# A change to a kernel

A Trainium2 kernel in Tile for eight cores. Each change is traced through the code before it is run; then its result is given, and at the end why.

## The reference

~~~python
import numpy as np
import jax
import jax.numpy as jnp
def _softmax(x, axis=-1):
    return jax.nn.softmax(x, axis=axis)
def _gelu(x):
    return jax.nn.gelu(x, approximate=True)
def _silu(x):
    return jax.nn.silu(x)
def _sigmoid(x):
    return jax.nn.sigmoid(x)
def _layernorm(x, axis=-1, eps=1e-05):
    m = jnp.mean(x, axis=axis, keepdims=True)
    v = jnp.var(x, axis=axis, keepdims=True)
    return (x - m) / jnp.sqrt(v + eps)
def _scatter_add(tgt, idx, src, axis=0):
    return tgt.at[idx].add(src)
def _segment_sum(src, seg, n):
    return jax.ops.segment_sum(src, seg, n)
kernel_name = 'mk_recurrent_d1_jaxref_r8_442af5'
def setup_float32(seed: int=0):
    np.random.seed(seed)
    _w = jnp.asarray
    def _L0_attn_setup():
        import jax, jax.numpy as jnp
        import numpy as np
        B, T, D = (1, 256, 512)
        H, G = (32, 8)
        HD = D // H
        REP = H // G
        KV_DIM = 2 * HD * G
        key = jax.random.key(0)
        k0, k1, k2, k3 = jax.random.split(key, 4)
        x = jax.random.normal(k0, (B, T, D), dtype=jnp.float32)
        Wq = jax.random.normal(k1, (D, D), dtype=jnp.float32) * 0.02
        Wkv = jax.random.normal(k2, (D, KV_DIM), dtype=jnp.float32) * 0.02
        Wo = jax.random.normal(k3, (D, D), dtype=jnp.float32) * 0.02
        bo = jnp.zeros((D,), dtype=jnp.float32)
        return {'x': x, 'Wq': Wq, 'Wkv': Wkv, 'Wo': Wo, 'bo': bo}
    _L0_attn_in = _L0_attn_setup()
    def _L0_ffn_setup():
        import jax, jax.numpy as jnp
        import numpy as np
        D_MODEL = 512
        D_HIDDEN = 1376
        RANK = 16
        BATCH, SEQ = (2, 256)
        def _matmul_lora(x, w, a, b, scale=1.0):
            out = jnp.einsum('bsd,hd->bsh', x, w)
            out = out + jnp.einsum('bsr,hr->bsh', jnp.einsum('bsd,rd->bsr', x, a), b) * scale
            return out
        key = jax.random.key(0)
        ks = jax.random.split(key, 10)
        s = 0.02
        return {'x': jax.random.normal(ks[0], (BATCH, SEQ, D_MODEL), jnp.float32), 'gate_w': jax.random.normal(ks[1], (D_HIDDEN, D_MODEL), jnp.float32) * s, 'up_w': jax.random.normal(ks[2], (D_HIDDEN, D_MODEL), jnp.float32) * s, 'down_w': jax.random.normal(ks[3], (D_MODEL, D_HIDDEN), jnp.float32) * s, 'gate_a': jax.random.normal(ks[4], (RANK, D_MODEL), jnp.float32) * s, 'gate_b': jax.random.normal(ks[5], (D_HIDDEN, RANK), jnp.float32) * s, 'up_a': jax.random.normal(ks[6], (RANK, D_MODEL), jnp.float32) * s, 'up_b': jax.random.normal(ks[7], (D_HIDDEN, RANK), jnp.float32) * s, 'down_a': jax.random.normal(ks[8], (RANK, D_HIDDEN), jnp.float32) * s, 'down_b': jax.random.normal(ks[9], (D_MODEL, RANK), jnp.float32) * s}
    _L0_ffn_in = _L0_ffn_setup()
    _d = {'L0_attn_x': _L0_attn_in['x'], 'L0_attn_Wq': _L0_attn_in['Wq'], 'L0_attn_Wkv': _L0_attn_in['Wkv'], 'L0_attn_Wo': _L0_attn_in['Wo'], 'L0_attn_bo': _L0_attn_in['bo'], 'L0_ffn_gate_w': _L0_ffn_in['gate_w'], 'L0_ffn_up_w': _L0_ffn_in['up_w'], 'L0_ffn_down_w': _L0_ffn_in['down_w'], 'L0_ffn_gate_a': _L0_ffn_in['gate_a'], 'L0_ffn_gate_b': _L0_ffn_in['gate_b'], 'L0_ffn_up_a': _L0_ffn_in['up_a'], 'L0_ffn_up_b': _L0_ffn_in['up_b'], 'L0_ffn_down_a': _L0_ffn_in['down_a'], 'L0_ffn_down_b': _L0_ffn_in['down_b']}
    _x0 = _d['L0_attn_x']
    _d['L0_attn_x'] = jax.random.normal(jax.random.fold_in(jax.random.key(0), 1), (2, 1024, 512), dtype=_x0.dtype)
    del _x0
    return _d
def reference_float32(L0_attn_x, L0_attn_Wq, L0_attn_Wkv, L0_attn_Wo, L0_attn_bo, L0_ffn_gate_w, L0_ffn_up_w, L0_ffn_down_w, L0_ffn_gate_a, L0_ffn_gate_b, L0_ffn_up_a, L0_ffn_up_b, L0_ffn_down_a, L0_ffn_down_b):
    def _L0_attn_ref(x, Wq, Wkv, Wo, bo):
        import jax, jax.numpy as jnp
        import numpy as np
        B, T, D = (1, 256, 512)
        H, G = (32, 8)
        HD = D // H
        REP = H // G
        KV_DIM = 2 * HD * G
        b, t, d = x.shape
        q = jnp.dot(x, Wq).reshape(b, t, H, HD).transpose(0, 2, 1, 3)
        kv = jnp.dot(x, Wkv).reshape(b, t, G, 2, HD).transpose(2, 3, 0, 1, 4)
        k, v = (kv[:, 0], kv[:, 1])
        k = jnp.broadcast_to(k[:, :, None], (G, b, REP, t, HD)).reshape(b, H, t, HD)
        v = jnp.broadcast_to(v[:, :, None], (G, b, REP, t, HD)).reshape(b, H, t, HD)
        scores = jnp.einsum('bhqd,bhkd->bhqk', q, k)
        causal = jnp.triu(jnp.ones((t, t), dtype=bool), 1)
        scores = jnp.where(causal[None, None], -jnp.inf, scores)
        weights = jax.nn.softmax(scores * (1.0 / HD ** 0.5), axis=-1)
        ctx = jnp.einsum('bhqk,bhkd->bhqd', weights, v)
        ctx = ctx.transpose(0, 2, 1, 3).reshape(b, t, d)
        return jnp.dot(ctx, Wo) + bo
    def _L0_ffn_ref(x, gate_w, up_w, down_w, gate_a, gate_b, up_a, up_b, down_a, down_b):
        import jax, jax.numpy as jnp
        import numpy as np
        D_MODEL = 512
        D_HIDDEN = 1376
        RANK = 16
        BATCH, SEQ = (2, 256)
        def _matmul_lora(x, w, a, b, scale=1.0):
            out = jnp.einsum('bsd,hd->bsh', x, w)
            out = out + jnp.einsum('bsr,hr->bsh', jnp.einsum('bsd,rd->bsr', x, a), b) * scale
            return out
        gate = _matmul_lora(x, gate_w, gate_a, gate_b)
        up = _matmul_lora(x, up_w, up_a, up_b)
        hidden = jax.nn.silu(gate) * up
        out = _matmul_lora(hidden, down_w, down_a, down_b)
        return out
    x = L0_attn_x
    xn = _layernorm(x, axis=-1)
    s = _L0_attn_ref(xn, L0_attn_Wq, L0_attn_Wkv, L0_attn_Wo, L0_attn_bo)
    g = _silu(_L0_ffn_ref(xn, L0_ffn_gate_w, L0_ffn_up_w, L0_ffn_down_w, L0_ffn_gate_a, L0_ffn_gate_b, L0_ffn_up_a, L0_ffn_up_b, L0_ffn_down_a, L0_ffn_down_b))
    x = x + s * g
    return x
_drawn_inputs = setup_float32
def setup_float32(seed=0):
    import zlib
    import numpy as np
    out = dict(_drawn_inputs(seed))
    spreads = {'L0_attn_bo': (0.0, 0.8)}
    factors = {'L0_attn_Wq': 8.0,
     'L0_attn_Wkv': 8.0,
     'L0_attn_Wo': 8.0,
     'L0_ffn_gate_w': 8.0,
     'L0_ffn_up_w': 8.0,
     'L0_ffn_down_w': 8.0,
     'L0_ffn_gate_a': 8.0,
     'L0_ffn_gate_b': 8.0,
     'L0_ffn_up_a': 8.0,
     'L0_ffn_up_b': 8.0,
     'L0_ffn_down_a': 8.0,
     'L0_ffn_down_b': 8.0}
    for name, (base, spread) in spreads.items():
        noise = np.random.default_rng([zlib.crc32(name.encode()), seed]).standard_normal(out[name].shape)
        drawn = base * np.exp(spread * noise) if base else spread * noise
        out[name] = jnp.asarray(drawn.astype(out[name].dtype))
    for name, factor in factors.items():
        out[name] = (out[name] * factor).astype(out[name].dtype)
    return out
def setup_inputs():
    return {k: jnp.asarray(v).astype(jnp.bfloat16) for k, v in setup_float32(0).items()}
def reference(**inputs):
    out = reference_float32(**{k: v.astype(jnp.float32) for k, v in inputs.items()})
    return jax.tree.map(lambda v: v.astype(jnp.bfloat16), out)
~~~

## The kernel

This version passes the check below. Parts that the changes do not touch are left out, as marked.

~~~python
from contextlib import ExitStack
import concourse.bass as bass
import concourse.tile as tile
from concourse import mybir
BF = mybir.dt.bfloat16
F16 = mybir.dt.float16
F32 = mybir.dt.float32
ALU = mybir.AluOpType
ACTF = mybir.ActivationFunctionType
AX = mybir.AxisListType
PSUM = bass.MemoryType.PSUM
D = 512
HID = 1376
SH = HID // 8
RANK = 16
NT = 11
# ... lines 17 to 23 stand in the diff
def hw(t):
    return 128 if t < 10 else HID - 1280
def kernel(tc: tile.TileContext, ins: dict, outs: list) -> None:
    nc = tc.nc
    ins = {k: v[:] for k, v in ins.items()}
    x = ins["L0_attn_x"]
    out = outs[0][:]
    pid = nc.partition_id()
    c = pid % 4
    b = pid // 4
    with (
        tc.tile_pool(name="const", bufs=1) as cp,
        tc.tile_pool(name="work", bufs=2) as wp,
        tc.tile_pool(name="pp", bufs=8) as pp,
        tc.tile_pool(name="ps_s", bufs=3, space=PSUM) as ps_s,
        tc.tile_pool(name="ps_a", bufs=1, space=PSUM) as ps_a,
        tc.tile_pool(name="ps_m", bufs=1, space=PSUM) as ps_m,
        tc.manual_schedule(),
    ):
        ve, ac, gp, pe = nc.vector, nc.scalar, nc.gpsimd, nc.tensor
        xown = cp.tile([128, 2, 512], BF, name="xown")
        xv = x.rearrange("b (t i f) d -> b f i t d", t=2, i=128, f=4)
        nc.sync.dma_start(out=xown[:, 0, :], in_=xv[bass.ds(b, 1), bass.ds(c, 1), :, 0, :])
        ac.dma_start(out=xown[:, 1, :], in_=xv[bass.ds(b, 1), bass.ds(c, 1), :, 1, :])
        wkv = cp.tile([128, 4, 256], BF, name="wkv")
        nc.sync.dma_start(out=wkv[:], in_=ins["L0_attn_Wkv"].rearrange("(k p) n -> p k n", p=128))
        wq = cp.tile([128, 4, 512], BF, name="wq")
        gub = cp.tile([86, 2, 2, 16], BF, name="gub")
        gua = cp.tile([112, 2, 2, 512], BF, name="gua")
        dwa = cp.tile([80, HID], BF, name="dwa")
        db = cp.tile([64, 16], BF, name="db")
        ones_f = cp.tile([128, 128], F32, name="ones_f")
# ... lines 56 to 69 stand in the diff
        nc.sync.dma_start(out=db[:], in_=ins["L0_ffn_down_b"][bass.ds(pid * 64, 64), :])
        for f in range(2):
            for r0, r1, src in (
                (0, 64, ins["L0_ffn_down_w"][bass.ds(pid * 64, 64), :]),
                (64, 80, ins["L0_ffn_down_a"]),
            ):
                nc.sync.dma_start(
                    out=dwa[r0:r1, f * 688 : f * 688 + 688].rearrange("p (r s) -> p r s", r=8),
                    in_=src.rearrange("p (r f s) -> f p r s", r=8, f=2)[f],
                )
        ident_f = cp.tile([128, 128], F32, name="ident_f")
        id16 = cp.tile([128, 128], F16, name="id16")
        idb = cp.tile([128, 128], BF, name="idb")
        rgu = cp.tile([112, 2, 2, 86], BF, name="rgu")
        rdn = cp.tile([80, 64], BF, name="rdn")
# ... lines 85 to 94 stand in the diff
        )
        for g in range(4):
            gp.iota(
# ... lines 98 to 103 stand in the diff
                allow_small_or_imprecise_dtypes=True,
            )
        ve.memset(rgu[64:96, :, :, :], 0.0)
        wkvv = wkv[:].rearrange("p k (h g a e) -> p k h g a e", h=2, g=4, a=2)
        wk2 = cp.tile([128, 4, 4, 2, 16], BF, name="wk2")
        wv2 = cp.tile([128, 4, 2, 4, 16], BF, name="wv2")
        wq2 = cp.tile([128, 4, 4, 4, 2, 16], BF, name="wq2")
        wqv = wq[:].rearrange("p k (g h r e) -> p k h r g e", g=4, h=2, r=4)
        vaug = cp.tile([128, 2, 8, 4, 32], F16, name="vaug")
        vz = vaug[:].rearrange("p b j g e -> p (b j g) e")
        gp.memset(vz[:, :, 16:32], 0.0)
        gp.memset(vz[:, :, 16:17], 1.0)
        tab = cp.tile([128, 2, 5], F32, name="tab")
        sel = cp.tile([128, 2, 5], F32, name="sel")
        m4 = cp.tile([128, 4, 32], BF, name="m4")
        mask = cp.tile([128, 32], BF, name="mask")
        selv = cp.tile([128, 64], F16, name="selv")
        own, nown, e16, qb, qm = ([sel[:, h, i : i + 1] for h in range(2)] for i in range(5))
        half = (b, 1 - b)
        xnT = cp.tile([128, 4, 256], F16, name="xnT")
        kT = [[cp.tile([128, 4, 128], F16, name=f"kT{h}{q}") for q in range(2)] for h in range(2)]
# ... lines 125 to 136 stand in the diff
                pe.matmul(pz[:], zz[:, 0:128], zz[:], start=True, stop=True)
        def place_wq():
            for h in range(2):
                for rep in range(4):
                    ve.tensor_copy(wq2[:, :, rep, :, bass.ds(half[h], 1), :].squeeze(3), wqv[:, :, h, rep])
        send = cp.tile([128, SBW], BF, name="send")
        wgu = cp.tile([128, 8, 2, 8, 86], BF, name="wgu")
        wdn = cp.tile([128, 8, NT, 64], BF, name="wdn")
        wguf = wgu[:].rearrange("p a f r s -> p a (f r s)")
        def prep_bt():
            pb = ps_s.tile([128, 4, 86], F32, name="mb", tag="S")
            for a in range(2):
                for f in range(2):
                    pe.matmul(
                        pb[96:112, 2 * a + f, :], gub[:, a, f, :], idb[0:86, 0:86], start=True, stop=True,
                        tile_position=(0, 96),
                    )
            ac.copy(rgu[96:112].rearrange("p a f s -> p (a f) s"), pb[96:112])
        def prep_bd():
            pb = ps_s.tile([128, 64], F32, name="mbd", tag="S")
            pe.matmul(pb[64:80], db[:], idb[0:64, 0:64], start=True, stop=True, tile_position=(0, 64))
            ac.copy(rdn[64:80], pb[64:80])
        def prep_gu(f):
            pw = ps_s.tile([128, 8, 128], F32, name="mw", tag="S")
            for a in range(2):
                for k in range(4):
                    pe.matmul(
                        pw[:, 4 * a + k, 0:86], gua[:, a, f, k * 128 : k * 128 + 128], rgu[:, a, f, :],
                        start=True, stop=True,
                    )
            ac.copy(
                send[:, 4 * SH * f : 4 * SH * (f + 1)].rearrange("p (a s) -> p a s", a=8), pw[:, :, 0:86]
            )
        def prep_dn():
            pd = ps_s.tile([128, 16, 64], F32, name="md", tag="S")
            for t in range(NT):
                m = hw(t)
                pe.matmul(pd[0:m, t, :], dwa[:, 128 * t : 128 * t + m], rdn[:], start=True, stop=True)
            ve.tensor_scalar(
# ... lines 176 to 216 stand in the diff
        ve.tensor_scalar(tab[:, 1, 2:3], rowi[:], 0.0, None, op0=ALU.is_equal)
# ... lines 218 to 242 stand in the diff
            if t == 0:
                pq = ps_a.tile([128, 4, 128], F32, name="mq0", tag="O")
            else:
                pq = ps_m.tile([128, 4, 128], F32, name="mq", tag="m")
            for rep in range(4):
                for k in range(4):
                    pe.matmul(
                        pq[:, rep, :], wq2[:, k, rep].rearrange("p g z e -> p (g z e)"),
                        xnT[:, k, 128 * t : 128 * t + 128], start=k == 0, stop=k == 3,
                    )
            if t == 0:
                ac.activation(qT[0][t][:], pq[:], ACTF.Identity, bias=qb[0], scale=qm[0])
                pqs.append(pq)
# ... lines 256 to 302 stand in the diff
                ve.tensor_copy(
                    vaug[:, h, 4 * q : 4 * q + 4, :, 0:16], pv[:, h].rearrange("p j (g e) -> p j g e", g=4)
                )
        def load_rest():
            gp.memset(wo[:, :, 0:1], 0.0)
            gp.memset(bo[:, 0:1], 0.0)
            for gl in range(2):
                for h in range(2):
                    nc.sync.dma_start(
                        out=wo[64 * gl : 64 * gl + 64, 2 * h : 2 * h + 2, :],
                        in_=ins["L0_attn_Wo"].rearrange("(gp gl h p) d -> gl h p gp d", gp=2, gl=2, h=2, p=64)[gl, h],
                    )
            nc.sync.dma_start(out=bo[:], in_=ins["L0_attn_bo"].unsqueeze(0))
        pending, late = [], []
        hid = cp.tile([128, NT + 1, 256], BF, name="hid")
        g2 = cp.tile([128, 2, 512], F32, name="g2")
        good = cp.tile([128, 4, 4, 4], F32, name="good")
        gsum = cp.tile([128, 2], F32, name="gsum")
        gall = cp.tile([128, 8, 2], BF, name="gall")
        goodn = cp.tile([1, 1], mybir.dt.int32, name="goodn")
        ctxT = [cp.tile([128, 4, 128], BF, name=f"ctx{t}") for t in range(2)]
        def ffn_up(tt):
            ts = slice(128 * tt, 128 * tt + 128)
            for u0 in range(0, NT, 2):
                nu = min(2, NT - u0)
                m = hw(u0)
                pg = ps_m.tile([128, 2, 2, 128], F32, name="mg", tag="m")
                for a in (1, 0):
                    for u in range(nu):
                        for k in range(4):
                            o = 128 * (u0 + u)
                            pe.matmul(
                                pg[0:m, a, u, :], wguf[:, 4 * a + k, o : o + m], xnT[:, k, ts],
                                start=k == 0, stop=k == 3,
                            )
                    if a == 1:
                        yield
                sb = wp.tile([128, 2, 2, 128], F32, name="sb")
                ve.tensor_copy(sb[0:m, :, 0:nu], pg[0:m, :, 0:nu])
                def post(u0=u0, nu=nu, m=m, sb=sb):
                    th = wp.tile([128, 2, 128], F32, name="th")
                    ac.activation(th[0:m, 0:nu], sb[0:m, 0, 0:nu], ACTF.Tanh, scale=0.5)
                    gu = wp.tile([128, 2, 128], F32, name="gu")
                    gp.tensor_tensor(gu[0:m, 0:nu], sb[0:m, 0, 0:nu], sb[0:m, 1, 0:nu], op=ALU.mult)
                    late.append(lambda: ve.scalar_tensor_tensor(
                        hid[0:m, u0 : u0 + nu, ts], th[0:m, 0:nu], 1.0, gu[0:m, 0:nu], op0=ALU.add, op1=ALU.mult
                    ))
                pending.append(post)
                yield
        def ffn_down(t):
            pf = ps_m.tile([128, 512], F32, name="mf", tag="m")
            for u in range(NT):
                m = hw(u)
                pe.matmul(
                    pf[:].rearrange("p (r d) -> p r d", r=8),
                    hid[0:m, u, t * 128 : t * 128 + 128],
                    wdn[0:m, :, u, :],
                    start=u == 0, stop=u == NT - 1,
                )
                if u % 2 and u < 10:
                    yield
            sb = wp.tile([128, 512], F32, name="sb2")
            (ac.copy if t else ve.tensor_copy)(sb[:], pf[:])
            def post():
                th = wp.tile([128, 512], F32, name="th2")
                ac.activation(th[:], sb[:], ACTF.Tanh, scale=0.5)
                late.append(lambda: ve.scalar_tensor_tensor(
                    g2[:, t, :], th[:], 1.0, sb[:], op0=ALU.add, op1=ALU.mult
                ))
            pending.append(post)
            yield
        every = [[cp.tile([128, 8, 256], BF, name=f"every{t}{q}") for q in range(2)] for t in range(2)]
        def wo_mm(t, us, first, last):
            if first:
                pos[t] = (ps_s if t else ps_m).tile([128, 512], F32, name="mo", tag="S" if t else "m")
                pe.matmul(pos[t][:], onesb[:], bo[:], start=True, stop=False)
            for u in us:
                pe.matmul(pos[t][:], ctxT[t][:, u, :], wo[:, u, :], start=False, stop=last and u == us[-1])
        pos = {}
        def finish(t, again=False):
            y = wp.tile([128, 512], F32, name="y")
            yo = wp.tile([128, 512], BF, name="yo")
            last = t == 1 and not again
            outs_ = [e[:] for e in every[t]] + ([gall[:]] if last else [])
            with tc.collective(replica_groups=GROUPS, shared_outs=outs_, sems=len(outs_)) as cc:
                incs = []
                if last:
                    ve.tensor_scalar(good[:], good[:], 0.0, None, op0=ALU.is_equal)
                    ve.tensor_reduce(gsum[:, 0:1], good[:].rearrange("p a b c -> p (a b c)"), axis=AX.X, op=ALU.add)
                    ve.tensor_copy(gsend[:, 0:1], gsum[:, 0:1])
# ... lines 393 to 401 stand in the diff
                    ))
                for q in range(2):
                    cc.wait_inc(cc.sems[q], incs[q], acquire=[every[t][q][:]])
                if last:
                    cc.wait_inc(cc.sems[2], ginc, acquire=[gall[:]])
            for q in range(2):
                qs = slice(256 * q, 256 * q + 256)
                for bb in range(2):
                    (nc.sync if bb == 0 or t == 0 else nc.scalar).dma_start(
                        out=out[bb].rearrange("(t i c) d -> t i c d", t=2, i=128, c=4)[t][:, :, qs],
                        in_=every[t][q][:, 4 * bb : 4 * bb + 4, :],
                    )
        def sets_of(t):
            d = 4 * t
            out = []
            for h in range(2):
                out += [[(h, d, 0, 0)], [(h, d + 1, 32, 0), (h, d + 3, 96, 384)]]
                if h == 0:
                    out.append([(0, d + 2, 64, 0), (1, d + 2, 64, 256)])
                out += [[(h, j, 0, 0)] for j in range(d)]
            return out
        sets = [(t, ps) for t in range(2) for ps in sets_of(t)]
        left = {(t, h): 4 + 4 * t for t in range(2) for h in range(2)}
        Os = {}
        def scores(st):
            t, ps = st
            S = [ps_s.tile([128, 2, 512], F32, name="S", tag="S") for _ in range(2)]
            for h, j, i0, c0 in ps:
                n = 128 - i0
                for g in range(4):
                    pe.matmul(
                        S[g // 2][:, g % 2, c0 : c0 + 4 * n].rearrange("p (r n) -> p r n", r=4),
# ... lines 434 to 437 left out
            return S
        def expo(st, S):
            P = pp.tile([128, 2, 512], BF, name="P")
            ac.activation(P[:], S[:], ACTF.Exp, scale=0.25)
            return P
        def masks(st, P, eng2):
            t, ps = st
            for u, (h, j, i0, c0) in enumerate(ps):
                n = 128 - i0
                if j >= 4 * t:
                    dv = P[:, :, c0 : c0 + 4 * n].rearrange("p g (r n) -> p g r n", r=4)[:, :, :, 0:32]
                    (eng2 if u else ve).tensor_tensor(
                        dv, dv, mask[:].unsqueeze(1).unsqueeze(1).to_broadcast([128, 2, 4, 32]), op=ALU.mult
                    )
        def pv(t, part, Ps):
# ... lines 453 to 465 left out
        def norm_copy(t, h):
            osb = wp.tile([128, 4, 128], BF, name="osb")
            if (t, h) == (1, 1):
                ac.copy(osb[:, 0:2], Os[t, h][:, 0:2])
# ... lines 470 to 473 left out
        def norm_div(nm):
            t, h, osb = nm
            tp = ps_a.tile([128, 6, 128], BF, name="tp", tag="O")
            pt, pc = tp[:, 0:4], tp[:, 4:6]
            for r in range(4):
                pe.transpose(pt[:, r, :], osb[:, r, :], idb[:])
            R = wp.tile([128, 4, 4], F32, name="R")
            ptv = pt.rearrange("p r (g e) -> p r g e", g=4)
            L = wp.tile([128, 4, 4], F32, name="L")
            ve.tensor_scalar(L[:], ptv[:, :, :, 16], 2.0**-104, None, op0=ALU.max)
            ve.reciprocal(R[:], L[:])
            cq = wp.tile([128, 4, 4, 16], BF, name="cq")
            ve.tensor_tensor(
                cq[:].rearrange("p g r e -> p r g e"), ptv[:, :, :, 0:16],
                R[:].unsqueeze(3).to_broadcast([128, 4, 4, 16]), op=ALU.mult,
            )
            W = wp.tile([128, 4, 4], F32, name="W")
            gp.tensor_scalar(W[:], R[:], 2.0**-120, 2.0**102, op0=ALU.max, op1=ALU.min)
            gp.tensor_tensor(good[:, 2 * t + h], W[:], R[:], op=ALU.subtract)
            return t, h, cq, pc
        def norm_ctx(nm):
            t, h, cq, pc = nm
            for u in range(2):
                pe.transpose(pc[:, u, :], cq[:, 2 * u : 2 * u + 2].rearrange("p g r e -> p (g r e)"), idb[:])
            ve.tensor_copy(ctxT[t][:, 2 * h : 2 * h + 2, :], pc)
# ... lines 499 to 512 stand in the diff
            cown = cp.tile([128, 1], F32, name="cown")
            later = cp.tile([128, 4, 4, 32], F32, name="later")
            gp.iota(pos4[:], pattern=[[1, 4]], base=0, channel_multiplier=0, allow_small_or_imprecise_dtypes=True)
            ve.tensor_copy(cown[:], pos4[:, bass.ds(c, 1)])
            gp.iota(
                later[:], pattern=[[128, 4], [1, 4], [4, 32]], base=0, channel_multiplier=-4,
                allow_small_or_imprecise_dtypes=True,
            )
            ve.tensor_scalar(later[:], later[:], cown[:], -1e30, op0=ALU.is_gt, op1=ALU.mult)
            lat = later[:].rearrange("p j f i -> p (j f i)")
            for t in range(2):
                w = 512 * (t + 1)
                for h in range(2):
                    cq = wp.tile([128, 4, 4, 16], BF, name="cq")
                    for g in range(4):
                        for r in range(4):
                            S = ps_s.tile([128, 1024], F32, name="Sx", tag="S")
                            for q in range(t + 1):
                                pe.matmul(
                                    S[:, 512 * q : 512 * q + 512], qT[h][t][32 * g : 32 * g + 32, r, :],
                                    kT[h][q][32 * g : 32 * g + 32].rearrange("p j n -> p (j n)"),
                                    start=True, stop=True,
                                )
                            ss = wp.tile([128, 1024], F32, name="ss")
                            if t:
                                ve.tensor_copy(ss[:, 0:512], S[:, 0:512])
                            ve.tensor_tensor(ss[:, w - 512 : w], S[:, w - 512 : w], lat, op=ALU.add)
                            mx = wp.tile([128, 2], F32, name="mx")
                            ve.tensor_reduce(mx[:, 0:1], ss[:, 0:w], axis=AX.X, op=ALU.max)
                            ve.tensor_scalar(mx[:, 1:2], mx[:, 0:1], -0.25, None, op0=ALU.mult)
                            px = wp.tile([128, 1024], BF, name="px")
                            ls = wp.tile([128, 2], F32, name="ls")
                            ac.activation(
                                px[:, 0:w], ss[:, 0:w], ACTF.Exp, bias=mx[:, 1:2], scale=0.25, accum_out=ls[:, 0:1]
                            )
                            ve.reciprocal(ls[:, 1:2], ls[:, 0:1])
                            tx = ps_s.tile([128, 8, 128], BF, name="tx", tag="S")
                            for j in range(w // 128):
                                pe.transpose(tx[:, j, :], px[:, 128 * j : 128 * j + 128], idb[:])
                            pxT = wp.tile([128, 8, 128], BF, name="pxT")
                            ve.tensor_copy(pxT[:, 0 : w // 128], tx[:, 0 : w // 128])
                            ox = ps_a.tile([128, 16], F32, name="ox", tag="O")
                            for j in range(w // 128):
                                pe.matmul(
                                    ox[:], pxT[:, j, :], vaug[:, h, j, g, 0:16], start=j == 0, stop=j == w // 128 - 1
                                )
                            ve.tensor_scalar(cq[:, g, r, :], ox[:], ls[:, 1:2], None, op0=ALU.mult)
                    pcx = ps_a.tile([128, 2, 128], BF, name="pcx", tag="O")
                    for u in range(2):
                        pe.transpose(pcx[:, u, :], cq[:, 2 * u : 2 * u + 2].rearrange("p g r e -> p (g r e)"), idb[:])
# ... lines 563 to 572 stand in the diff
                f()
            q.clear()
        def between(n):
            if n == 0:
                q_mm(1)
                k_recv(0, 1)
                k_recv(1, 1)
                for h in range(2):
                    gp.tensor_scalar(qT[h][1][:], qraw[:], qm[h], qb[h], op0=ALU.mult, op1=ALU.add)
# ... lines 582 to 589 stand in the diff
        def do_pv():
            nonlocal nm, stage
            while todo:
                t, part, Ps = todo.pop(0)
                if pv(t, part, Ps):
                    nm, stage = norm_copy(t, part[0]), 1
                    break
        for n, st in enumerate(sets):
            S = scores(st)
# ... lines 599 to 606 stand in the diff
                for P in old[1]:
                    masks(old[0], P, gp if n > 3 else ve)
            flush(pending)
            P1 = expo(st, S[1])
# ... lines 611 to 624 stand in the diff
                for part in ps:
                    (other if part[0] != ps[0][0] else todo).append((t, part, Ps))
                if ps[0][:2] == (1, 4 * t):
                    todo.extend(other)
                    other.clear()
                if stage != 2 and n != 1:
                    do_pv()
            flush(late)
            stage += stage > 0
            old = (st, (P0, P1))
        flush(pending)
        flush(late)
        todo.append((1, old[0][1][0], old[1]))
        do_pv()
        next(f1, None)
        next(f1, None)
        nm = norm_div(nm)
        for _ in f1:
            flush(pending)
            flush(late)
        flush(pending)
        wo_mm(1, range(2), True, False)
        norm_ctx(nm)
        flush(late)
        wo_mm(1, range(2, 4), False, True)
# ... lines 650 to 652 left out
        ve.tensor_reduce(gsum[0:1, 1:2], pgc[:], axis=AX.X, op=ALU.add)
# ... lines 654 to 657 left out
~~~

## The check

Each version is built for the chip and then run in the instruction-level simulator with its race detector on. The run must end, and the outputs must be finite and agree with the reference within bounds. A version can fail by a data race, a semaphore race, a deadlock, NaN or inf, wrong values, a read of memory that it has not written, or a refusal by the build. The simulator fills memory that was never written with NaN and refuses most reads of bytes that still belong to an earlier tile. Tile gives a tile its slot at its first write; tiles of one tag take their slots in the order in which the code first writes them, while other ready work may be reordered; a deadlock over slots is found when the kernel is built.

## Change 1, to the kernel above

~~~diff
--- before.py
+++ after.py
@@ -17,7 +17,7 @@
 SBW = 2 * 4 * SH + NT * 64
 SHIFT = 152.0
 EPS = 1e-5
-FFN_SLOT = 3
+FFN_SLOTS = (2, 3, 4) + tuple(range(6, 18))
 GROUPS = [list(range(8))]
 def input_shard_spec():
     return {}
@@ -56,14 +56,13 @@
         zz = cp.tile([128, 512], BF, name="zz")
         ve.memset(ones_f[:], 1.0)
         ve.memset(zz[:], 0.0)
-        ve.memset(gua[64:96, :, :, :], 0.0)
         wo = cp.tile([128, 4, 512], BF, name="wo")
         bo = cp.tile([1, 512], BF, name="bo")
         def fsl(n):
             return ins[n][bass.ds(pid * SH, SH), :].rearrange("(f p) d -> p f d", p=86)
+        nc.sync.dma_start(out=wq[:], in_=ins["L0_attn_Wq"].rearrange("(k p) n -> p k n", p=128))
         for a, n in enumerate(("gate", "up")):
             nc.sync.dma_start(out=gub[:, a, :, :], in_=fsl(f"L0_ffn_{n}_b"))
-        nc.sync.dma_start(out=wq[:], in_=ins["L0_attn_Wq"].rearrange("(k p) n -> p k n", p=128))
         for a, n in enumerate(("gate", "up")):
             nc.sync.dma_start(out=gua[0:86, a, :, :], in_=fsl(f"L0_ffn_{n}_w"))
             nc.sync.dma_start(out=gua[96:112, a, :, :], in_=ins[f"L0_ffn_{n}_a"].unsqueeze(1).to_broadcast([16, 2, 512]))
@@ -85,10 +84,8 @@
         onec = cp.tile([128, 1], BF, name="onec")
         gsend = cp.tile([128, 2], BF, name="gsend")
         onesb = cp.tile([1, 128], BF, name="onesb")
-        epst = cp.tile([128, 1], F32, name="epst")
         rowi = cp.tile([128, 1], F32, name="rowi")
         mrow = cp.tile([128, 4, 32], F32, name="mrow")
-        ve.memset(epst[:], EPS)
         gp.affine_select(
             out=ident_f[:], in_=ones_f[:], pattern=[[-1, 128]], compare_op=ALU.is_equal,
             fill=0.0, base=0, channel_multiplier=1,
@@ -98,6 +95,7 @@
                 rowi[32 * g : 32 * g + 32, :], pattern=[[0, 1]], base=0, channel_multiplier=1,
                 allow_small_or_imprecise_dtypes=True,
             )
+        gp.memset(gua[64:96, :, :, :], 0.0)
         for g in range(4):
             gp.iota(
                 mrow[32 * g : 32 * g + 32, :, :], pattern=[[1, 4], [4, 32]], base=-g, channel_multiplier=-4,
@@ -125,12 +123,11 @@
         qT = [[cp.tile([128, 4, 128], F16, name=f"qT{h}{t}") for t in range(2)] for h in range(2)]
         stats = cp.tile([128, 2, 6], F32, name="stats")
         mv = cp.tile([128, 2, 2], F32, name="mv")
-        sd = cp.tile([128, 2], F32, name="sd")
         rs = cp.tile([128, 2], F32, name="rs")
         kb = cp.tile([128, 2], F32, name="kb")
-        kvs = cp.tile([128, 2, 8, 32], F16, name="kvs")
-        kraw = cp.tile([128, 8, 8, 32], F16, name="kraw")
-        vraw = cp.tile([128, 8, 8, 32], F16, name="vraw")
+        kvs = cp.tile([128, 2, 2, 4, 32], F16, name="kvs")
+        kraw = [cp.tile([128, 4, 8, 32], F16, name=f"kraw{t}") for t in range(2)]
+        vraw = [cp.tile([128, 4, 8, 32], F16, name=f"vraw{t}") for t in range(2)]
         def busy(n, pool=ps_m, tag="m"):
             pz = pool.tile([128, 512], F32, name="pz", tag=tag)
             for _ in range(n):
@@ -176,41 +173,13 @@
                 send[:, 8 * SH : SBW - 64], pd[:, 0:10].rearrange("p t d -> p (t d)"), 0.5, None, op0=ALU.mult
             )
             ve.tensor_scalar(send[0:96, SBW - 64 : SBW], pd[0:96, 10, :], 0.5, None, op0=ALU.mult)
+        warm = cp.tile([128, 1], F32, name="warm")
+        ac.activation(warm[:], ones_f[:, 0:1], ACTF.Exp, scale=-1.0)
         ve.tensor_copy(id16[:], ident_f[:])
         ve.tensor_copy(idb[:], ident_f[:])
         ve.tensor_copy(selv[:], id16[:, bass.ds(b * 64, 64)])
-        for t in range(2):
-            ve.bn_stats(stats[:, t, :], xown[:, t, :])
-            ve.bn_aggr(mv[:, t, :], stats[:, t, :])
-            ac.activation(sd[:, t : t + 1], mv[:, t, 1:2], ACTF.Sqrt, bias=epst[:])
-        warm = cp.tile([128, 1], F32, name="warm")
-        ac.activation(warm[:], sd[:, 1:2], ACTF.Exp, scale=-1.0)
-        xns = []
-        for t in range(2):
-            ve.reciprocal(rs[:, t : t + 1], sd[:, t : t + 1])
-            xn = wp.tile([128, 512], F16, name="xn")
-            ve.tensor_scalar(
-                xn[:], xown[:, t, :], mv[:, t, 0:1], rs[:, t : t + 1], op0=ALU.subtract, op1=ALU.mult
-            )
-            xns.append(xn)
-        for h in range(2):
-            ve.tensor_copy(wk2[:, :, :, bass.ds(half[h], 1), :].squeeze(3), wkvv[:, :, h, :, 0, :])
-        pts = []
-        busy(10)
-        for t in range(2):
-            pt = ps_s.tile([128, 4, 128], F16, name="mt", tag="S")
-            for k in range(4):
-                pe.transpose(pt[:, k, :], xns[t][:, k * 128 : k * 128 + 128], id16[:])
-            pts.append(pt)
-        ve.tensor_copy(xnT[:, :, 0:128], pts[0][:])
-        ac.copy(xnT[:, :, 128:256], pts[1][:])
-        for h in range(2):
-            ve.tensor_copy(wv2[:, :, h, :, :], wkvv[:, :, h, :, 1, :])
-        ve.tensor_copy(rgu[0:86].rearrange("p a f s -> p (a f) s"), idb[0:86, 0:86].unsqueeze(1).to_broadcast([86, 4, 86]))
         ve.tensor_copy(rdn[0:64], idb[0:64, 0:64])
         ve.memset(send[96:128, SBW - 64 : SBW], 0.0)
-        prep_bt()
-        busy(1)
         ve.tensor_scalar(tab[:, 0, 0:1], rowi[:], 16.0, None, op0=ALU.is_lt)
         ve.tensor_scalar(tab[:, 1, 0:1], rowi[:], 16.0, None, op0=ALU.is_ge)
         ve.tensor_scalar(tab[:, 0, 2:3], rowi[:], 16.0, None, op0=ALU.is_equal)
@@ -218,25 +187,52 @@
         ve.tensor_scalar(tab[:, :, 1:2], tab[:, :, 0:1], -0.5, None, op0=ALU.mult)
         ve.tensor_scalar(tab[:, :, 3:4], tab[:, :, 2:3], -SHIFT, None, op0=ALU.mult)
         ve.tensor_scalar(tab[:, :, 4:5], tab[:, :, 2:3], -1.0, 1.0, op0=ALU.mult, op1=ALU.add)
+        busy(8)
+        ve_ = cp.tile([128, 2], F32, name="ve_")
+        mhalf = cp.tile([128, 1], F32, name="mhalf")
+        gp.memset(mhalf[:], -0.5)
+        def ln(t):
+            ve.bn_stats(stats[:, t, :], xown[:, t, :])
+            ve.bn_aggr(mv[:, t, :], stats[:, t, :])
+            gp.tensor_scalar(ve_[:, t : t + 1], mv[:, t, 1:2], EPS, None, op0=ALU.add)
+            gp.tensor_tensor(rs[:, t : t + 1], ve_[:, t : t + 1], mhalf[:], op=ALU.pow)
+            if t == 0:
+                for h in range(2):
+                    ve.tensor_copy(sel[:, h : h + 1, :], tab[:, bass.ds(half[h], 1), :])
+            xn = wp.tile([128, 512], F16, name="xn")
+            ve.tensor_scalar(
+                xn[:], xown[:, t, :], mv[:, t, 0:1], rs[:, t : t + 1], op0=ALU.subtract, op1=ALU.mult
+            )
+            pt = ps_s.tile([128, 4, 128], F16, name="mt", tag="S")
+            for k in range(4):
+                pe.transpose(pt[:, k, :], xn[:, k * 128 : k * 128 + 128], id16[:])
+            return pt
+        def kv_mm(t, a):
+            w = (wk2, wv2)[a]
+            p_ = ps_s.tile([128, 128], F32, name="mk", tag="S")
+            for k in range(4):
+                pe.matmul(
+                    p_[:], w[:, k].rearrange("p a b e -> p (a b e)"), xnT[:, k, 128 * t : 128 * t + 128],
+                    start=k == 0, stop=k == 3,
+                )
+            ac.copy(kvs[:, a, t].rearrange("p j s -> p (j s)"), p_[:])
+        pt0 = ln(0)
         for h in range(2):
-            ve.tensor_copy(sel[:, h : h + 1, :], tab[:, bass.ds(half[h], 1), :])
+            ve.tensor_copy(wk2[:, :, :, bass.ds(half[h], 1), :].squeeze(3), wkvv[:, :, h, :, 0, :])
+        ve.tensor_copy(xnT[:, :, 0:128], pt0[:])
+        for h in range(2):
+            ve.tensor_copy(wv2[:, :, h, :, :], wkvv[:, :, h, :, 1, :])
+        kv_mm(0, 0)
+        kv_mm(0, 1)
+        ve.tensor_copy(rgu[0:86].rearrange("p a f s -> p (a f) s"), idb[0:86, 0:86].unsqueeze(1).to_broadcast([86, 4, 86]))
         place_wq()
+        pt1 = ln(1)
+        ve.tensor_copy(xnT[:, :, 128:256], pt1[:])
         ve.tensor_scalar(m4[:], mrow[:], 0.0, None, op0=ALU.is_ge)
         ve.tensor_copy(mask[:].unsqueeze(1), m4[:, bass.ds(c, 1), :])
         ve.memset(onesb[:], 1.0)
         ve.memset(onec[:], 1.0)
         ve.memset(gsend[:], 0.0)
-        kf = kvs[:].rearrange("p a j s -> p a (j s)")
-        pk = []
-        for a, w in enumerate((wk2, wv2)):
-            p_ = ps_s.tile([128, 256], F32, name="mk", tag="S")
-            for k in range(4):
-                pe.matmul(
-                    p_[:], w[:, k].rearrange("p a b e -> p (a b e)"), xnT[:, k, :], start=k == 0, stop=k == 3,
-                )
-            pk.append(p_)
-        ac.copy(kf[:, 0, :], pk[0][:])
-        ac.copy(kf[:, 1, :], pk[1][:])
         qraw = cp.tile([128, 4, 128], F16, name="qraw")
         pqs = []
         def q_mm(t):
@@ -256,47 +252,49 @@
             else:
                 ve.tensor_copy(qraw[:], pq[:])
         stack = ExitStack()
-        cc = stack.enter_context(
-            tc.collective(replica_groups=GROUPS, shared_outs=[kraw[:], vraw[:], wgu[:], wdn[:]], sems=5)
-        )
-        incs = [
-            cc.remote_dma_broadcast_einops(
-                dst[:], kvs[:, a], remote_sem=cc.sems[a], repeat="R p j s -> S p j R s"
-            )
-            for a, dst in enumerate((kraw, vraw))
-        ]
+        landing = [kraw[0][:], vraw[0][:], wgu[:], kraw[1][:], vraw[1][:], wdn[:]]
+        cc = stack.enter_context(tc.collective(replica_groups=GROUPS, shared_outs=landing, sems=7))
+        def cast(n, dst, src, pattern):
+            inc = cc.remote_dma_broadcast_einops(dst, src, remote_sem=cc.sems[n], repeat=pattern)
+            return lambda: cc.wait_inc(cc.sems[n], inc, acquire=[dst])
+        def cast_kv(t):
+            return [cast(2 * t + a, (kraw, vraw)[a][t][:], kvs[:, a, t], "R p j s -> S p j R s") for a in range(2)]
+        def cast_gu(f):
+            return cast(
+                4 + f, wgu[:, :, f], send[:, 4 * SH * f : 4 * SH * (f + 1)].rearrange("p (a s) -> p a s", a=8),
+                "R p a s -> S p a R s",
+            )
+        def cast_dn():
+            return cast(
+                6, wdn[:], send[:, 8 * SH :].rearrange("p (t d) -> p t d", d=64), "R p t d -> S p R t d"
+            )
+        lands = cast_kv(0)
+        q_mm(0)
+        prep_bt()
         prep_gu(0)
+        lands.append(cast_gu(0))
+        kv_mm(1, 0)
+        kv_mm(1, 1)
         prep_bd()
-        q_mm(0)
         prep_gu(1)
-        for f in range(2):
-            incs.append(cc.remote_dma_broadcast_einops(
-                wgu[:, :, f], send[:, 4 * SH * f : 4 * SH * (f + 1)].rearrange("p (a s) -> p a s", a=8),
-                remote_sem=cc.sems[2 + f], repeat="R p a s -> S p a R s",
-            ))
-        for a, dst in enumerate((kraw[:], vraw[:], wgu[:, :, 0], wgu[:, :, 1])):
-            cc.wait_inc(cc.sems[a], incs[a], acquire=[dst])
-        def send_down():
-            inc = cc.remote_dma_broadcast_einops(
-                wdn[:], send[:, 8 * SH :].rearrange("p (t d) -> p t d", d=64),
-                remote_sem=cc.sems[4], repeat="R p t d -> S p R t d",
-            )
-            cc.wait_inc(cc.sems[4], inc, acquire=[wdn[:]])
-            stack.close()
+        lands += cast_kv(1)
+        lands.append(cast_gu(1))
         def k_recv(h, q):
             eng = gp if q or h else ve
-            if q == 0 and h == 0:
-                ve.tensor_scalar(kb[:, 0:1], kraw[:, 0, 0, 0:1], nown[0], e16[0], op0=ALU.mult, op1=ALU.add)
+            if q == 0:
+                ve.tensor_scalar(
+                    kb[:, h : h + 1], kraw[0][:, 0, 4 * h, 0:1], nown[h], e16[h], op0=ALU.mult, op1=ALU.add
+                )
             eng.tensor_scalar(
                 kT[h][q][:].rearrange("p j (c s) -> p j c s", c=4),
-                kraw[:, 4 * q : 4 * q + 4, 4 * h : 4 * h + 4, :], own[h], kb[:, h : h + 1], op0=ALU.mult, op1=ALU.add,
+                kraw[q][:, :, 4 * h : 4 * h + 4, :], own[h], kb[:, h : h + 1], op0=ALU.mult, op1=ALU.add,
             )
         def v_recv(q):
             pv = ps_m.tile([128, 2, 4, 64], F32, name="mvv", tag="m")
             for h in range(2):
                 for jj in range(4):
                     pe.matmul(
-                        pv[:, h, jj, :], vraw[:, 4 * q + jj, 4 * h : 4 * h + 4, :].rearrange("p c s -> p (c s)"),
+                        pv[:, h, jj, :], vraw[q][:, jj, 4 * h : 4 * h + 4, :].rearrange("p c s -> p (c s)"),
                         selv[:], start=True, stop=True,
                     )
             for h in range(2):
@@ -393,9 +391,12 @@
                     ginc = cc.remote_dma_broadcast_einops(
                         gall[:], gsend[:], remote_sem=cc.sems[2], repeat="R p f -> S p R f"
                     )
+                if not last:
+                    ve.scalar_tensor_tensor(y[:], pos[t][:], 0.5, g2[:, t], op0=ALU.mult, op1=ALU.mult)
                 for q in range(2):
                     qs = slice(256 * q, 256 * q + 256)
-                    ve.scalar_tensor_tensor(y[:, qs], pos[t][:, qs], 0.5, g2[:, t, qs], op0=ALU.mult, op1=ALU.mult)
+                    if last:
+                        ve.scalar_tensor_tensor(y[:, qs], pos[t][:, qs], 0.5, g2[:, t, qs], op0=ALU.mult, op1=ALU.mult)
                     ve.tensor_tensor(yo[:, qs], y[:, qs], xown[:, t, qs], op=ALU.add)
                     incs.append(cc.remote_dma_broadcast_einops(
                         every[t][q][:], yo[:, qs], remote_sem=cc.sems[q], repeat="R p f -> S p R f"
@@ -499,14 +500,15 @@
         def fill1():
             yield from ffn_up(0)
             yield from ffn_down(0)
+            up1 = ffn_up(1)
+            yield next(up1)
+            yield next(up1)
             wo_mm(0, range(1), True, False)
             yield
             wo_mm(0, range(1, 4), False, True)
-            flush(pending)
-            flush(late)
             finish(0)
             yield
-            yield from ffn_up(1)
+            yield from up1
             yield from ffn_down(1)
         def exact():
             pos4 = cp.tile([128, 4], F32, name="pos4")
@@ -563,10 +565,13 @@
                     ve.tensor_copy(ctxT[t][:, 2 * h : 2 * h + 2, :], pcx[:])
                 wo_mm(t, range(4), True, True)
                 finish(t, again=True)
+        prep_dn()
+        lands.append(cast_dn())
+        for land in lands:
+            land()
+        stack.close()
         k_recv(0, 0)
-        ve.tensor_scalar(kb[:, 1:2], kraw[:, 0, 4, 0:1], nown[1], e16[1], op0=ALU.mult, op1=ALU.add)
-        prep_dn()
-        send_down()
+        k_recv(1, 0)
         f1 = fill1()
         def flush(q):
             for f in q:
@@ -582,8 +587,9 @@
             elif n == 1:
                 v_recv(0)
                 busy(1, ps_a, "O")
-            elif n == 2:
-                busy(3)
+            elif n == 3:
+                load_rest()
+            elif n == 5:
                 v_recv(1)
         todo, old, nm, stage = [], None, None, 0
         other = []
@@ -599,8 +605,6 @@
             P0 = expo(st, S[0])
             if n == 0:
                 ve.tensor_scalar(qT[1][0][:], pqs[0][:], qm[1], qb[1], op0=ALU.mult, op1=ALU.add)
-                k_recv(1, 0)
-                load_rest()
             if stage == 3:
                 norm_ctx(nm)
             if old is not None:
@@ -611,14 +615,14 @@
             if n == 2:
                 do_pv()
             between(n)
-            if n >= FFN_SLOT:
+            if n in FFN_SLOTS:
                 next(f1, None)
             if stage == 3:
                 stage = 0
                 do_pv()
             elif stage == 2:
                 nm = norm_div(nm)
-            if n >= FFN_SLOT:
+            if n in FFN_SLOTS:
                 next(f1, None)
             if old is not None:
                 (t, ps), Ps = old
~~~

### Trace

1. Hunks in order.
   - `FFN_SLOT` becomes the tuple `FFN_SLOTS`.
   - `ve.memset(gua[64:96])` is removed, and the `wq` load moves before the `gub` loads.
   - `epst` and its memset go.
   - `gp.memset(gua[64:96, :, :, :], 0.0)` is added after the `rowi` iotas.
   - `sd` goes; `kvs`, `kraw` and `vraw` are split by `t`.
   - The layernorm is rewritten as `ln(t)` with `pow` on GpSimd (`ve_`, `mhalf`). `kv_mm` takes tag S, and the order of prep work changes.
   - The first collective has 7 semaphores and deferred waits (`lands`).
   - `k_recv` and `v_recv` read the split buffers.
   - `finish` computes a whole `y` when not last.
   - `fill1` advances `up1` by two steps before `wo_mm(0)` and drops its flushes.
   - `prep_dn`, the landings and `k_recv(1, 0)` precede the loop; `load_rest` and `v_recv(1)` move to n = 3 and n = 5.

2. FFN slots. `sets_of(0)` gives 2+1+2 = 5 sets and `sets_of(1)` gives 2+1+4+2+4 = 13, so n runs 0..17. The new tuple has 3+12 = 15 entries, which is 30 `next` calls; the old range 3..17 also gave 30. `fill1` yields 12+6+2+1+1+10+6 = 38, and the old one yielded 12+6+1+1+12+6 = 38. The tail's two calls plus its `for` loop finish the generator as before.

3. Bank of `ps_m` (bufs=1). Could `v_recv(1)` at n = 5 meet a half-filled `mg`? Slots 2, 3 and 4 make 6 calls, and an even call ends after `ve.tensor_copy(sb[0:m, :, 0:nu], pg[0:m, :, 0:nu])`. So the bank has no pending accumulation when `mvv` takes it. Likewise `yield next(up1)` twice ends past the `sb` copy, so `pos[0]` can have the slot. It is read out in `finish(0)` before `up1` resumes.

4. Do the removed flushes leave `g2[:, 0]` unwritten at `finish(0)`? `ffn_down(0)` ends on call 18, the second call of the ninth slot, n = 11. At n = 12 `flush(pending)` runs its post, and `flush(late)` at the end of n = 12 writes `g2`. `finish(0)` is call 22, the second call at n = 13. The write precedes the read. `hid` for unit 10 of half 0 is posted by call 12 (n = 8) and written during n = 9, while call 18 reads it.

5. `v_recv(1)` later. `vaug` entries 4..7 are first needed by the PV of set n = 5, which becomes `old` only at n = 6. `v_recv(1)` is traced at n = 5, so the order holds. `load_rest` at n = 3 precedes `wo_mm(0)` at n = 13.

6. `gua`. Writers, in traced order after the change:
   - `nc.sync.dma_start(out=gua[0:86, a, :, :], in_=fsl(f"L0_ffn_{n}_w"))`, for both a;
   - `nc.sync.dma_start(out=gua[96:112, a, :, :], ...)`, for both a;
   - then, some thirty lines down, `gp.memset(gua[64:96, :, :, :], 0.0)`.

   Before the change the memset stood ahead of the loads, so the load of rows 0..85 overwrote rows 64..85 and only rows 86..95 stayed zero. Is the order now reversed? The memset overlaps the load on rows 64..85. Tile tracks write-after-write from the traced order, so the memset waits for the loads and lands last. No other printed write to `gua` follows it. Rows 64..85, which hold 22 of the 86 weight rows in each (a, f) block, become zero.

7. Does anything mask those rows? `prep_gu` multiplies `gua[:, a, f, k*128:...]`, contraction over 112 partitions, by `rgu[:, a, f, :]`. `rgu[64:96]` is zeroed by `ve`, but `rgu[0:86]` is written afterwards with the identity, so rows 64..85 of `rgu` select columns 64..85. The matmul therefore yields `send` columns 64..85 holding only the LoRA product from rows 96..111, without the base `gate_w` and `up_w`. Each core does this for f = 0 and 1 and broadcasts it into `wgu`. So 22 of every 86 hidden units, 352 of 1376, use gate and up weights that lack their main term.

8. Size of the effect. The weights have spread 0.16 and `xn` unit variance, so a gate entry has spread about 0.16·√512 ≈ 3.6. In the affected units only the rank-16 term remains: its weights are products a·b with spread about 0.16·0.16·4 ≈ 0.10, giving about 2.3. Those hidden values are materially different, roughly a quarter of the sum into `ffn_down`. The gate `silu(ffn)` multiplies `s`, so `out` moves by far more than bf16 rounding. Everything stays finite.

9. Could it fail earlier as a race? The memset's dependence on the loads is tracked on one tile, so it is ordered and no race follows from it.

10. Layernorm operands. `ve_` is written by `gp.tensor_scalar` from `mv` in SBUF, and `mhalf` by `gp.memset` before `ln` is called. `pow` with exponent -0.5 on var+EPS gives the reciprocal root. All operands are in SBUF, as GpSimd needs because it cannot touch PSUM. Whether `pow` is accepted there the Trainium skill does not say, and no printed line refuses it. `sel` is copied inside `ln(0)` after the `tab` writes. `warm` reads `ones_f`, which is memset far above.

11. Collective. `cast_kv(0)` uses semaphores 0 and 1, `cast_gu(0)` 4, `cast_kv(1)` 2 and 3, `cast_gu(1)` 5 and `cast_dn` 6: seven distinct, matching `sems=7`. Each is waited once by its closure in the `lands` loop before `stack.close()`. `kvs[:, a, t]`, the two gu halves of `send`, and its down part are disjoint ranges, so later writes do not touch a source in flight. `prep_dn` precedes `cast_dn`.

12. `k_recv`: `kb[:, h]` is written at q = 0 for both h, before `k_recv(·, 1)` at n = 0 reads it. `kraw[q][:, :, 4h:4h+4, :]` matches the pattern `S p j R s` with j = 4 and R = 8. In `finish`, `y` for t = 0 is written whole before its slices are read.

13. Weighing. Slots, generator order and semaphores close. The one fault is the moved memset, certain on every schedule because Tile keeps the traced write order. The forecast is a completed run with finite but wrong outputs. The residual doubt is the `pow` operand on GpSimd.

Verdict before the run: it gives wrong values (chance of passing: 3 in 100).

### Result

The version gave wrong values.

~~~text
AssertionError: relative error 4.597119e-01 > 2e-2
assert 0.4597118583059812 < 0.02
~~~

## Trying a fix

Steps 6 to 8 found it: `gp.memset(gua[64:96, :, :, :], 0.0)` is traced after the loads of `gua[0:86]`, hence the finite relative error 0.4597 against 0.02. The repair must zero rows 86..95 before those loads, keeping the memset on GpSimd.

~~~diff
--- before.py
+++ after.py
@@ -57,4 +57,5 @@
         ve.memset(ones_f[:], 1.0)
         ve.memset(zz[:], 0.0)
+        gp.memset(gua[64:96, :, :, :], 0.0)
         wo = cp.tile([128, 4, 512], BF, name="wo")
         bo = cp.tile([1, 512], BF, name="bo")
@@ -96,5 +97,4 @@
                 allow_small_or_imprecise_dtypes=True,
             )
-        gp.memset(gua[64:96, :, :, :], 0.0)
         for g in range(4):
             gp.iota(
~~~

With the memset traced first, both weight loads overwrite rows 64..85 and only rows 86..95 stay zero, so `prep_gu` again receives all 86 weight rows. No tile, slot or semaphore is added; the loads merely wait for the memset. What remains is a second numerical fault hidden by the first, such as in the new layernorm or the later `fill1` order; the printed lines show none, so a pass is likely. Chance of passing: 92 in 100.

The patched version passed the check.

The pass confirms that the place of the memset was the whole fault: 0.4597 is gone with every other hunk of the change in force. The patch cures it and keeps the fill on GpSimd. The plan was too strict in saying that rows 86..95 must be zeroed before those loads: no load writes these rows, and they need only be zero before `prep_gu` reads them. What had to come first was the fill's write to rows 64..85. It gives up the later place of the fill, behind `affine_select` and the `rowi` iotas, so the loads of `gua[0:86]` now wait for it. The patched version was not run on a chip.

## Why change 1 failed

Tile keeps overlapping writes in traced order, so where a zero fill and a load share rows, the later of the two in the code decides what they hold. Before the change, `ve.memset(gua[64:96, :, :, :], 0.0)` stood ahead of the loads, which then restored rows 64 to 85. A chip would be harmed too, since the generated order is the same; not run there.

The trace in hindsight. The forecast was right. Steps 6, 7 and 8 decided it; the counts of 22 rows, 352 units, 15 slots, 30 calls and 38 yields recount correctly.

Step 8 is false in "a gate entry has spread about 0.16·√512 ≈ 3.6": that is the base term alone, and with the LoRA term of about 2.3 the full entry is about 4.3.

Step 11 is false in "Each is waited once by its closure": `cc.wait_inc` only declares the count, and this core's later accesses to the acquired buffers wait.

Step 10 left open whether `pow` is accepted on GpSimd. The build accepted it, and the patched version passed with it, so it is accurate enough for the check's bound.

To carry over. When a memset that zero-fills a gap between loads is moved, compare its rows with each load's rows: where they overlap, as 64 to 96 does with 0 to 86, it must be traced before that load.
